# A change to a kernel

A Trainium2 kernel in raw Bass for eight cores. Each change is traced through the code before it is run; then its result is given, and at the end why.

## The inputs

From the reference program:

~~~python
kernel_name = 'mk_adaln_ffn_d2_seqx_r4_e9cbd0'
~~~

The reference program's inputs, by name, type and shape, before any split over the cores:

~~~text
x: float32 [64, 64, 1024]
cond_128: float32 [64, 128]
fside_S_0: float32 [64]
L0_cond_W0: float32 [128, 128]
L0_cond_b0: float32 [128]
L0_cond_W1: float32 [128, 128]
L0_cond_b1: float32 [128]
L0_cond_W2: float32 [128, 8]
L0_cond_b2: float32 [8]
L0_cond_weight: float32 [8, 64, 64, 1]
L0_cond_bias_k: float32 [8, 64]
L0_ffn_A: float32 [64, 16, 1024]
L0_ffn_B: float32 [64, 1024, 16]
L0_ffn_Wr: float32 [64, 1024]
L1_cond_weight: float32 [64, 16, 9]
L1_cond_c_weight: float32 [64, 128]
L1_ffn_qw: int32 [1024, 1024]
L1_ffn_sw: float32 []
L1_ffn_bias: float32 [1024]
~~~

## The kernel

This version passes the check below. Parts that the changes do not touch are left out, as marked.

~~~python
import numpy as np
import concourse.bass as bass
from concourse import mybir
from contextlib import ExitStack
NCORES = 8
def adaln_ffn_core(nc, x, xa, mlp, rowvec, mixk, wr, a1, an, b, q, conv_taps, sw, bias, out):
    f32, f32r, bf16, i32 = mybir.dt.float32, mybir.dt.float32r, mybir.dt.bfloat16, mybir.dt.int32
    ALU, ACT, AX = mybir.AluOpType, mybir.ActivationFunctionType, mybir.AxisListType
    P = 128
    T, _, L = x.shape
    NG, CG = 4, 16
    C = NG * CG
    BT = P // C
    NB = BT * T
    NK = rowvec.shape[1] - C - P - T
    ROWS = T * P
    E = HID = P
    LC = L // P
    KX = wr.shape[1] // LC
    JC = an.shape[0]
    R = JC * P // KX
    D = NO = L
    HALF = 512
    KH = JC // 2
    SCALING = 32.0 / R
    LOWEST = -3.4028234663852886e38
    PH = P // CG
    M = L // PH
    PAD = 4
    NQ = 2
    OG = C // NG
    assert M == P and PH * OG == P and BT == 2 and NB * C == ROWS == HALF and D == 2 * HALF and JC * P == 2 * HALF
    EMB, W0, B0, W1, B1, W2 = 0, NB, NB + HID, NB + HID + 1, NB + 2 * HID + 1, NB + 2 * HID + 2
    B2, FSIDE, SEL, OF = 0, NK, NK + C, NK + C + P
    WK = 0
    CW = WK + C * NK
    OWN = CW + C
    DIAG = OWN + BT
    BIAS_K = DIAG + NK
    BIAS_OWN = BIAS_K + P
    MIXK = BIAS_OWN + NK
    with ExitStack() as ctx:
        base = -(-nc.sbuf_base // 64) * 64
        SIZE = {f32: 4, f32r: 4, i32: 4, bf16: 2}
        free = [base]
        def sb(name, shape, dt=f32, at=free):
            size = SIZE[dt]
            for n in shape[1:]:
                size *= n
            here = at[0]
            at[0] += -(-size // 32) * 32
            return nc.alloc_sbuf_tensor_at(name, shape, dt, offset=here)
# ... lines 53 to 55 left out
        NRAW = 4
# ... lines 57 to 79 left out
        NLATE = 3
        early_at = [b_hi_end - NLATE * D * 4]
        early2_at = [b_lo_end - NLATE * D * 2]
# ... lines 83 to 114 left out
        wr_parts = sb("wr_parts", [P, LC, 2 * KX], f32r, xb_at)
        wr_raw = sb("wr_raw", [P, LC, KX], f32, xb_at)
# ... lines 117 to 121 left out
        bias_hi = sb("bias_hi", [P, T, P], f32r, stage_at)
        ones_r = sb("ones_r", [P, P], f32r, stage_at)
        assert stage_at[0] <= stage_end
        mlp_sb = sb("mlp_sb", [P, NB + 2 * HID + 2 + NK], f32, early_at)
        mixk_sb = sb("mixk_sb", [P, MIXK], f32, early_at)
        rowvec_sb = sb("rowvec_sb", [NB, NK + C + P + T], f32, early_at)
        h_mlp = sb("h_mlp", [HID, 2, NB], f32, early_at)
        ones = sb("ones", [P, P], f32, early_at)
        l_max = sb("l_max", [NB, 1], f32, early_at)
# ... lines 131 to 133 left out
        l_of = sb("l_of", [NB, T, NK], f32, early_at)
# ... lines 135 to 138 left out
        rsw = sb("rsw", [P, KX], f32, early_at)
# ... lines 140 to 148 left out
        e_inv = sb("e_inv", [P, T], f32, early2_at)
        gates = sb("gates", [P, T, P // KX, KX], f32, early2_at)
        ctx_own = sb("ctx_own", [NB, C], f32, early2_at)
        filler = sb("filler", [P, HALF], bf16, early2_at)
        assert early2_at[0] <= b_lo_end
        s_cut = prod[:, 0, :, :].rearrange("p c k -> p (c k)")[:, 0:T * KX].rearrange("p (t k) -> p t k", k=KX)
        s_rest = prod[:, 1, :, :].rearrange("p c k -> p (c k)")[:, 0:T * KX].rearrange("p (t k) -> p t k", k=KX)
        s_exp = prod[:, 0, :, :].rearrange("p c k -> p (c k)")[:, T * KX:2 * T * KX].rearrange("p (t k) -> p t k", k=KX)
        ctx_rows = nc.dram_tensor("ctx_rows", [NB, C], f32, kind="Internal").ap()
        x1_phases = nc.dram_tensor("x1_phases", [T, PH, P, M], f32, kind="Internal").ap()
        ps = ctx.enter_context(nc.psum_tensor("ps", [P, 8, HALF], f32))
        P0 = (0, 1, 2, 3)
        SC_T, SMALL, AGG_B = 4, 5, 7
        MLP, LOGITS, ATT, CTX = 0, 2 * NB, 2 * NB + NK, 2 * NB + (1 + T) * NK
        P1 = (6, 7, 0, 4)
        SC, RSW, G_T = 0, T * KX, 1
        MIX = ((2, 3, 4, 5), (6, 7, 0, 1), (6, 7, 0, 1), (6, 7, 0, 1))
        X1 = ((2, 3), (4, 5), (2, 3), (2, 3))
        X1_USER = (None, None, 0, 2)
        Z = (4, 6)
        Y = (0, 1)
        YCUT = [((0, HALF), (HALF, HALF))] * T
        def sem(name):
            return ctx.enter_context(nc.semaphore(name))
        mlp_in, rowvec_in, mixk_in = sem("mlp_in"), sem("rowvec_in"), sem("mixk_in")
        x_in = [sem(f"x_in{t}") for t in range(T)]
        wr_in, taps_in, bias_in = sem("wr_in"), sem("taps_in"), sem("bias_in")
        raw_in = [sem(f"raw_in{i}") for i in range(len(slots))]
        zeroed, consts, filler_sb = sem("zeroed"), sem("consts"), sem("filler_sb")
        hid_ps, hid_sb, logits_ps, att_ps = sem("hid_ps"), sem("hid_sb"), sem("logits_ps"), sem("att_ps")
        soft, soft_exp, l_of_sb, att_sb, att_own_sb = sem("soft"), sem("soft_exp"), sem("l_of_sb"), sem("att_sb"), sem("att_own_sb")
# ... lines 180 to 186 left out
        ctx_ps, ctx_sb, ctx_out, ctx_in = sem("ctx_ps"), sem("ctx_sb"), sem("ctx_out"), sem("ctx_in")
        b_own_step = sem("b_own_step")
        wr_hi_sb, wr_lo_sb, rsw_sb, rs_sb = sem("wr_hi_sb"), sem("wr_lo_sb"), sem("rsw_sb"), sem("rs_sb")
# ... lines 190 to 204 left out
        LOADS = [(("xa", 0), 4), (("xa", 1), 5), (("xa", 2), 6), (("xa", 3), 7), (("xa", 4), 8), (("xa", 5), 9),
# ... lines 206 to 211 left out
        ORDER = [load for load, _ in LOADS]
        SLOT = dict(LOADS)
        SOURCE = {"xa": xa, "a1": a1, "an": an, "b": b, "q": q}
        def users(which, n):
            place = ORDER.index((which, n))
            return [load for load in ORDER[:place] if SLOT[load] == SLOT[which, n]]
        def raw_of(which, n):
            return slots[SLOT[which, n]]
        def raw_arrived(which, n):
            return raw_in[SLOT[which, n]], 16 * (len(users(which, n)) + 1)
        def upper(plane):
            return plane.bitcast(bf16).rearrange("p (n two) -> p n two", two=2)[:, :, 1]
        def a_lo_of(c):
            return a_lo[:, c, :]
        def a1_raw(c):
            return raw_of("a1", c // 2)[:, c % 2 * HALF:(c % 2 + 1) * HALF]
        def pair(t, half):
            at = MIX[t][2 * half]
            return ps[:, at:at + 2, :].rearrange("p k n -> p (k n)").rearrange("p (c u n) -> p c u n", u=2, n=P)
        block = ctx.enter_context(nc.Block())
        @block.sync
        def _(sp):
            def raw_free(which, n):
                if which == "xa":
                    sp.wait_ge(x_lo_sb, n + 1)
                    sp.wait_ge(a0_lo_sb, n + 1)
                elif which == "a1":
                    sp.wait_ge(a1_lo_sb, 2 * n + 2)
                elif which == "an":
                    sp.wait_ge(rs_sb, n + 1)
                elif which == "b":
                    sp.wait_ge(b_lo_sb, n + 1)
                else:
                    sp.wait_ge(q_sb, n + 1)
            def load(which, n):
                if users(which, n):
                    raw_free(*users(which, n)[-1])
                slot = SLOT[which, n]
                dst = slots[slot][:, :]
                sp.dma_start(dst.bitcast(i32) if which == "q" else dst, SOURCE[which][n, :, :]).then_inc(raw_in[slot], 16)
            sp.dma_start(mlp_sb[:, :], mlp).then_inc(mlp_in, 16)
            load("xa", 0)
            sp.dma_start(rowvec_sb[:, :], rowvec).then_inc(rowvec_in, 16)
            load("xa", 1)
            load("xa", 2)
            sp.dma_start(mixk_sb[:, :], mixk).then_inc(mixk_in, 16)
            load("xa", 3)
            load("xa", 4)
            sp.dma_start(wr_raw[:, :, :].rearrange("p c k -> p (c k)"), wr).then_inc(wr_in, 16)
            for c in range(5, LC):
                load("xa", c)
# ... lines 263 to 266 left out
            for n in range(3):
                load("b", n)
            sp.wait_ge(ctx_sb, 1)
            sp.dma_start(ctx_rows, ctx_own[:, :]).then_inc(ctx_out, 16)
            for n in range(4, JC):
                load("an", n)
# ... lines 273 to 276 left out
            sp.dma_start(xb[:, 0, :], x[0, :, :]).then_inc(x_in[0], 16)
            sp.wait_ge(rsw_sb, 1)
            sp.wait_ge(agg_b_ps, 1)
            sp.dma_start(xb[:, 1, :], x[1, :, :]).then_inc(x_in[1], 16)
# ... lines 281 to 283 left out
            load("b", 7)
            sp.wait_ge(gates_sb, 1 + P // KX)
            sp.dma_start(xb[:, 3, :], x[3, :, :]).then_inc(x_in[3], 16)
            sp.dma_start(taps_raw[:, :, :, :].rearrange("p q g n -> p (q g n)"), conv_taps).then_inc(taps_in, 16)
            sp.dma_start(sw_bc[:, :], sw.broadcast_to([P, 1])).then_inc(bias_in, 16)
            sp.dma_start(bias_bc[:, :], bias.broadcast_to([P, NO])).then_inc(bias_in, 16)
            sp.dma_start(ctx_bc[:, :], ctx_rows.rearrange("(one b) o -> one (b o)", one=1)
                         .broadcast_to([P, NB * C])).then_inc(ctx_in, 16)
            for n in range(LC):
                load("q", n)
            def to_runs(t):
                sp.wait_ge(x1_ph_sb, 2 * (t + 1))
                sp.dma_start(x1_phases[t].rearrange("h r m -> r h m"), x1_ph[:, :, :]).then_inc(x1_phases_in[t], 16)
                if t == 0:
                    sp.wait_ge(runs_zeroed, 2)
                else:
                    sp.wait_ge(runs_lo_sb, BT * t)
                sp.wait_ge(x1_phases_in[t], 16)
                for lo, m0 in ((0, 1), (PAD, 0)):
                    sp.dma_start(runs[lo * CG:(lo + PAD) * CG, :, m0:m0 + M],
                                 x1_phases[t, PAD - lo:2 * PAD - lo, :, :].rearrange("h (c a) m -> (h c) a m", c=CG)).then_inc(runs_in[t], 16)
            def store(t):
                for h in range(2):
                    sp.wait_ge(y_sb, 2 * t + h + 1)
                    hs = slice(h * HALF, (h + 1) * HALF)
                    sp.dma_start(out[t, :, hs], xb[:, t, hs]).then_inc(y_out, 16)
# ... lines 310 to 315 left out
        def _(pool):
            pool.memset(ident[:, :], 0.0).then_inc(zeroed, 1)
            pool.wait_ge(zeroed, 1)
            pool.affine_select(out=ident[:, :], in_=ident[:, :], compare_op=ALU.not_equal, fill=1.0,
                               base=0, pattern=[[-1, P]], channel_multiplier=1).then_inc(consts, 1)
            pool.memset(ones[:, :], 1.0).then_inc(consts, 1)
            def add_bias(t):
                pool.wait_ge(x1_sb, 2 * (t + 1))
                pool.tensor_tensor(xb[:, t, :], xb[:, t, :], bias_bc[:, :], ALU.add).then_inc(x1_bias, 1)
            pool.wait_ge(mixk_in, 16)
            pool.wait_ge(att_own_sb, 2)
            pool.tensor_tensor(bias_terms[:, :, :], mixk_sb[:, BIAS_K:BIAS_K + P].unsqueeze(1).broadcast_to([P, T, P]),
                               att_own[:, :].unsqueeze(2).broadcast_to([P, T, P]), ALU.mult).then_inc(bias_terms_sb, 1)
            pool.wait_ge(bias_in, 32)
            for t in range(T):
                add_bias(t)
        @block.scalar
        def _(act):
            act.wait_ge(consts, 1)
            act.activation(warm[:, :], ident[:, 0:1], ACT.Gelu)
            act.wait_ge(mlp_in, 16)
            for n, at in enumerate((B0, B1)):
                act.wait_ge(hid_ps, n + 1)
                act.activation(h_mlp[:, n, :], ps[:, SMALL, MLP + n * NB:MLP + (n + 1) * NB], ACT.Gelu,
                               bias=mlp_sb[:, at:at + 1]).then_inc(hid_sb, 1)
            def xa_lead(c):
                act.wait_ge(*raw_arrived("xa", c))
                act.activation(x_hi[:, c, :], raw_of("xa", c)[:, 0:ROWS], ACT.Copy).then_inc(x_hi_sb, 1)
                if c >= 1:
                    act.activation(a_hi[:, c, :], raw_of("xa", c)[:, ROWS:ROWS + HALF], ACT.Copy).then_inc(a0_hi_sb, 1)
            def a_lead(c):
                if c < LC - 1:
                    act.wait_ge(step_ps, c + 1)
                else:
                    act.wait_ge(p_ps, T)
                act.wait_ge(*raw_arrived("a1", c // 2))
                act.activation(a_hi[:, c, :], a1_raw(c), ACT.Copy).then_inc(a1_hi_sb, 1)
            def row_sum(n):
                act.wait_ge(*raw_arrived("an", n))
                act.activation(raw_of("an", n)[:, :], raw_of("an", n)[:, :], ACT.Copy,
                               accum_out=rs_t[:, n:n + 1]).then_inc(rs_sb, 1)
            def p_lead(half, t):
                act.wait_ge(p_ps, T * half + t + 1)
                act.activation(p_hi[:, t, half * HALF:(half + 1) * HALF], ps[:, (P0, P1)[half][t], :],
                               ACT.Copy).then_inc(p_hi_sb, 1)
            def agg_lead(t):
                act.wait_ge(agg_w_sb, t + 1)
                act.activation(agg_hl[:, t, 0, :], agg_w[:, t, :], ACT.Copy).then_inc(agg_hi_sb, 1)
            def b_lead(n):
                act.wait_ge(*raw_arrived("b", n))
                if n == 0:
                    act.wait_ge(a1_lo_sb, LC)
                elif n <= 4:
                    act.wait_ge(rs_sb, n)
                if n >= JC - NLATE:
                    act.wait_ge(sc_ps, 1)
                act.activation(b_hi[:, n, :], raw_of("b", n)[:, :], ACT.Copy).then_inc(b_hi_sb, 1)
            def q_float(n):
                act.wait_ge(*raw_arrived("q", n))
                act.activation(q_hi[:, n, :], raw_of("q", n)[:, :].bitcast(i32), ACT.Copy).then_inc(q_sb, 1)
            def hg_lead(t, half):
                act.wait_ge(hg_sb, 2 * t + half + 1)
                act.activation(hg_hi[:, half * KH:(half + 1) * KH, t * P:(t + 1) * P], stage[:, half, :, :],
                               ACT.Copy).then_inc(hg_hi_sb, 1)
            def runs_lead(t):
                act.wait_ge(runs_in[t], 32)
                if t >= 1:
                    act.wait_ge(conv_ps, BT * t)
                for bt in range(BT):
                    gs = slice(bt * NG, (bt + 1) * NG)
                    act.activation(runs_hi[:, gs, :], runs[:, gs, :], ACT.Copy).then_inc(runs_hi_sb, 1)
            def z_lead(t):
                act.wait_ge(z_sb, BT * (t + 1))
                if t >= 2:
                    act.wait_ge(y_ps, 2 * (t - 1))
                for h in range(2):
                    hs = slice(h * PH // 2, (h + 1) * PH // 2)
                    act.activation(z_hi[t % 2][:, hs, :], z[:, hs, :], ACT.Copy).then_inc(z_hi_sb, 1)
            xa_lead(0)
            xa_lead(1)
            act.activation(warm[:, :], ident[:, 0:1], ACT.Exp)
            xa_lead(2)
            xa_lead(3)
            act.wait_ge(soft, 3)
            act.activation(l_exp[:, :], l_exp[:, :], ACT.Exp, accum_out=l_sum[:, :]).then_inc(soft_exp, 1)
            xa_lead(4)
            act.wait_ge(wr_in, 16)
            act.activation(wr_parts[:, :, 0:KX], wr_raw[:, :, :], ACT.Copy).then_inc(wr_hi_sb, 1)
            xa_lead(5)
            xa_lead(6)
            xa_lead(7)
            act.wait_ge(consts, 2)
            act.activation(ones_r[:, :], ones[:, :], ACT.Copy).then_inc(ones_r_sb, 1)
            a_lead(0)
            a_lead(1)
            a_lead(2)
            act.wait_ge(bias_terms_sb, 1)
            act.activation(bias_hi[:, :, :], bias_terms[:, :, :], ACT.Copy).then_inc(bias_hi_sb, 1)
            agg_lead(0)
            a_lead(3)
# ... lines 416 to 420 left out
            act.wait_ge(sc_t_ps, 1)
            act.activation(sc_t[:, :], ps[:, SC_T, :], ACT.Copy).then_inc(sc_t_sb, 1)
            a_lead(6)
            agg_lead(2)
# ... lines 425 to 431 left out
            act.wait_ge(agg_b_ps, 1)
            act.activation(agg_b[:, :, :].rearrange("p t n -> p (t n)"), ps[:, AGG_B, :], ACT.Copy).then_inc(agg_b_sb, 1)
            row_sum(3)
            b_lead(0)
# ... lines 436 to 478 left out
        def _(dve):
            dve.memset(filler[:, :], 1.0).then_inc(filler_sb, 1)
            def xa_rest(c):
                dve.wait_ge(x_hi_sb, c + 1)
                dve.tensor_tensor(x_lo[:, c, :], raw_of("xa", c)[:, 0:ROWS], x_hi[:, c, :].bitcast(f32),
                                  ALU.subtract).then_inc(x_lo_sb, 1)
                if c == 0:
                    dve.wait_ge(a0_first_sb, 1)
                else:
                    dve.wait_ge(a0_hi_sb, c)
                dve.tensor_tensor(a_lo_of(c), raw_of("xa", c)[:, ROWS:ROWS + HALF], a_hi[:, c, :].bitcast(f32),
                                  ALU.subtract).then_inc(a0_lo_sb, 1)
            def a_rest(c):
                dve.wait_ge(a1_hi_sb, c + 1)
                dve.tensor_tensor(a_lo_of(c), a1_raw(c), a_hi[:, c, :].bitcast(f32), ALU.subtract).then_inc(a1_lo_sb, 1)
            def mix_terms(t):
                kernels = mixk_sb[:, WK:WK + C * NK].rearrange("p (o k) -> p o k", k=NK)
                dve.tensor_tensor(prod[:, t % 2, :, :], kernels, att[:, t, :].unsqueeze(1).broadcast_to([P, C, NK]),
                                  ALU.mult).then_inc(mix_step, 1)
            def mix_sum(t):
                dve.wait_ge(mix_step, 2 * t + 1)
                dve.tensor_reduce(agg_sum[:, t % 2, :], prod[:, t % 2, :, :], AX.X, ALU.add).then_inc(mix_step, 1)
                dve.wait_ge(mix_step, 2 * t + 2)
                dve.tensor_tensor(agg_w[:, t, :].rearrange("p (c b g) -> p c b g", b=BT, g=NG),
                                  agg_sum[:, t % 2, :].rearrange("p (c g) -> p c g", g=NG).unsqueeze(2).broadcast_to([P, CG, BT, NG]),
                                  mixk_sb[:, OWN:OWN + BT].unsqueeze(1).unsqueeze(3).broadcast_to([P, CG, BT, NG]),
                                  ALU.mult).then_inc(agg_w_sb, 1)
            def agg_rest(t):
                dve.wait_ge(agg_hi_sb, t + 1)
                dve.tensor_tensor(agg_hl[:, t, 1, :], agg_w[:, t, :], agg_hl[:, t, 0, :].bitcast(f32),
                                  ALU.subtract).then_inc(agg_lo_sb, 1)
            def p_rest(half, t):
                ks = slice(half * HALF, (half + 1) * HALF)
                dve.wait_ge(p_hi_sb, T * half + t + 1)
                dve.tensor_tensor(p_lo[:, t, ks], ps[:, (P0, P1)[half][t], :], p_hi[:, t, ks].bitcast(f32),
                                  ALU.subtract).then_inc(p_lo_sb, 1)
# ... lines 515 to 528 left out
            def gated(t):
                ts = slice(t * P, (t + 1) * P)
                for half in range(2):
                    dve.wait_ge(h_sum, 2 * t + half + 1)
                    dve.tensor_tensor(stage[:, half, :, :], stage[:, half, :, :],
                                      g_t[:, ts].unsqueeze(1).broadcast_to([P, KH, P]), ALU.mult).then_inc(hg_sb, 1)
            def hg_rest(t):
                for half in range(2):
                    cs, ts = slice(half * KH, (half + 1) * KH), slice(t * P, (t + 1) * P)
                    dve.wait_ge(hg_hi_sb, 2 * t + half + 1)
                    dve.tensor_tensor(hg_lo[:, cs, ts], stage[:, half, :, :], hg_hi[:, cs, ts].bitcast(f32),
                                      ALU.subtract).then_inc(hg_lo_sb, 1)
            def b_rest(n):
                dve.wait_ge(b_hi_sb, n + 1)
                if n == JC - NLATE:
                    dve.wait_ge(g_t_ps, 1)
                dve.tensor_tensor(b_lo[:, n, :], raw_of("b", n)[:, :], b_hi[:, n, :].bitcast(f32),
                                  ALU.subtract).then_inc(b_lo_sb, 1)
            def x1_half(t, h):
                xs = xb[:, t, h * HALF:(h + 1) * HALF]
                dve.wait_ge(x1_ps, 2 * t + h + 1)
                dve.wait_ge(x_in[t], 16)
                if t >= 1 and h == 0:
                    dve.wait_ge(x1_phases_in[t - 1], 16)
                dve.scalar_tensor_tensor(out=x1_ph[:, :, h * HALF // PH:(h + 1) * HALF // PH].rearrange("p h m -> p m h"),
                                         in0=ps[:, X1[t][h], :].rearrange("p (m h) -> p m h", h=PH), scalar=SCALING,
                                         in1=xs.rearrange("p (m h) -> p m h", h=PH),
                                         op0=ALU.mult, op1=ALU.add).then_inc(x1_ph_sb, 1)
                dve.scalar_tensor_tensor(out=xs, in0=ps[:, X1[t][h], :], scalar=SCALING, in1=xs,
                                         op0=ALU.mult, op1=ALU.add).then_inc(x1_sb, 1)
            def runs_rest(t):
                for bt in range(BT):
                    gs = slice(bt * NG, (bt + 1) * NG)
                    dve.wait_ge(runs_hi_sb, BT * t + bt + 1)
                    dve.tensor_tensor(runs_lo[:, gs, :], runs[:, gs, :], runs_hi[:, gs, :].bitcast(f32),
                                      ALU.subtract).then_inc(runs_lo_sb, 1)
            def z_sum(t):
                for bt in range(BT):
# ... lines 567 to 573 left out
                    if t >= 1 and bt == 0:
                        dve.wait_ge(z_lo_sb, 2 * t)
                    dve.tensor_tensor(zs, parts[:, 0, :, :, :], add, ALU.add).then_inc(z_step, 1)
                    dve.wait_ge(z_step, n + 1)
                    dve.tensor_tensor(zs, parts[:, 1, :, :, :], zs, ALU.add).then_inc(z_sb, 1)
            def z_rest(t):
                for h in range(2):
                    hs = slice(h * PH // 2, (h + 1) * PH // 2)
                    dve.wait_ge(z_hi_sb, 2 * t + h + 1)
                    dve.tensor_tensor(z_lo[t % 2][:, hs, :], z[:, hs, :], z_hi[t % 2][:, hs, :].bitcast(f32),
                                      ALU.subtract).then_inc(z_lo_sb, 1)
            def result(t):
                dve.wait_ge(x1_bias, t + 1)
                for h in range(2):
                    xs = xb[:, t, h * HALF:(h + 1) * HALF]
                    dve.wait_ge(y_ps, 2 * t + h + 1)
                    dve.scalar_tensor_tensor(out=xs, in0=ps[:, Y[h], :], scalar=sw_bc[:, 0:1], in1=xs,
                                             op0=ALU.mult, op1=ALU.add).then_inc(y_sb, 1)
            dve.wait_ge(*raw_arrived("xa", 0))
            dve.tensor_copy(a_hi[:, 0, :], raw_of("xa", 0)[:, ROWS:ROWS + HALF]).then_inc(a0_first_sb, 1)
            xa_rest(0)
            dve.wait_ge(rowvec_in, 16)
            dve.wait_ge(logits_ps, 1)
            dve.tensor_tensor(l_exp[:, :], ps[0:NB, SMALL, LOGITS:LOGITS + NK], rowvec_sb[:, B2:B2 + NK], ALU.add).then_inc(soft, 1)
            dve.wait_ge(soft, 1)
            dve.tensor_reduce(l_max[:, :], l_exp[:, :], AX.X, ALU.max).then_inc(soft, 1)
            dve.wait_ge(soft, 2)
            dve.tensor_scalar(out=l_exp[:, :], in0=l_exp[:, :], scalar1=l_max[:, 0:1], scalar2=None,
                              op0=ALU.subtract).then_inc(soft, 1)
            xa_rest(1)
            xa_rest(2)
            xa_rest(3)
            dve.wait_ge(soft_exp, 1)
            dve.reciprocal(l_inv[:, :], l_sum[:, :]).then_inc(soft, 1)
            dve.wait_ge(soft, 4)
            dve.scalar_tensor_tensor(out=l_of[:, :, :], in0=l_exp[:, :].unsqueeze(1).broadcast_to([NB, T, NK]), scalar=l_inv[:, 0:1],
                                     in1=rowvec_sb[:, OF:OF + T].unsqueeze(2).broadcast_to([NB, T, NK]),
                                     op0=ALU.mult, op1=ALU.mult).then_inc(l_of_sb, 1)
            xa_rest(4)
            dve.wait_ge(wr_in, 16)
            dve.tensor_reduce(rsw[:, :], wr_raw[:, :, :].rearrange("p c k -> p k c"), AX.X, ALU.add).then_inc(rsw_sb, 1)
            dve.wait_ge(att_ps, 1)
            dve.tensor_copy(att[:, :, :], ps[:, SMALL, ATT:ATT + T * NK].rearrange("p (t k) -> p t k", k=NK)).then_inc(att_sb, 1)
            dve.wait_ge(mixk_in, 16)
            dve.wait_ge(att_sb, 1)
            dve.tensor_tensor(att_diag[:, :, :], att[:, :, :],
                              mixk_sb[:, DIAG:DIAG + NK].unsqueeze(1).broadcast_to([P, T, NK]), ALU.mult).then_inc(att_own_sb, 1)
            dve.tensor_tensor(b_own_terms[:, :, :], att[:, :, :],
                              mixk_sb[:, BIAS_OWN:BIAS_OWN + NK].unsqueeze(1).broadcast_to([P, T, NK]), ALU.mult).then_inc(b_own_step, 1)
            xa_rest(5)
            dve.wait_ge(att_own_sb, 1)
            dve.tensor_reduce(att_own[:, :], att_diag[:, :, :], AX.X, ALU.add).then_inc(att_own_sb, 1)
            dve.wait_ge(b_own_step, 1)
            dve.tensor_reduce(b_own[:, :], b_own_terms[:, :, :], AX.X, ALU.add).then_inc(b_own_step, 1)
            dve.wait_ge(wr_hi_sb, 1)
            dve.tensor_tensor(wr_parts[:, :, KX:2 * KX], wr_raw[:, :, :], wr_parts[:, :, 0:KX].bitcast(f32),
                              ALU.subtract).then_inc(wr_lo_sb, 1)
            dve.wait_ge(ctx_ps, 1)
            dve.tensor_tensor(ctx_own[:, :], ps[0:NB, SMALL, CTX:CTX + C], rowvec_sb[:, FSIDE:FSIDE + C], ALU.add).then_inc(ctx_sb, 1)
            xa_rest(6)
            mix_terms(0)
            xa_rest(7)
            mix_sum(0)
            mix_terms(1)
            a_rest(0)
            a_rest(1)
            agg_rest(0)
            mix_sum(1)
# ... lines 642 to 648 left out
            dve.wait_ge(bias_hi_sb, 1)
            dve.tensor_tensor(bias_lo[:, :, :], bias_terms[:, :, :], bias_hi[:, :, :].bitcast(f32), ALU.subtract).then_inc(bias_lo_sb, 1)
            mix_sum(3)
            a_rest(5)
            agg_rest(2)
            a_rest(6)
            dve.wait_ge(s_pre_ps, 1)
            dve.tensor_reduce(s_pre[:, :, :], ps[:, SC_T, :].rearrange("p (t u k) -> p t k u", u=2, k=KX), AX.X, ALU.add).then_inc(s_pre_sb, 1)
            a_rest(7)
            p_rest(0, 0)
# ... lines 659 to 665 left out
            dve.wait_ge(sc_ps, 1)
            dve.tensor_copy(rsw_all[:, :], ps[:, SMALL, RSW:RSW + KX]).then_inc(b_own_step, 1)
            dve.wait_ge(b_own_step, 3)
            for t in range(T):
# ... lines 670 to 724 left out
            dve.tensor_tensor(taps[:, :, :, 1, :], taps_raw[:, :, :, :], taps[:, :, :, 0, :].bitcast(f32),
                              ALU.subtract).then_inc(taps_lo_sb, 1)
            dve.wait_ge(taps_lo_sb, 1)
            dve.memset(runs[0:PAD * CG, :, 0:1], 0.0).then_inc(runs_zeroed, 1)
# ... lines 729 to 758 left out
        def _(pe):
            def keep_clock(n):
                for _ in range(n):
                    pe.matmul(ps[:, P1[0], :], filler[:, 0:P], filler[:, :], start=True, stop=True)
            def hidden_part(bank, c, t, part, first, final):
                w, v = (x_hi, x_lo, x_hi)[part], (a_hi[:, c, :], upper(a_hi[:, c, :]), a_lo_of(c))[part]
                w = w[:, c, t * P:(t + 1) * P]
                if part >= 1:
                    w = upper(w)
                return pe.matmul(ps[:, bank, :], w, v,
                                 start=(first and part == 0), stop=(final and part == 2))
            def step(c):
                steps(range(c, c + 1))
            def steps(chunks):
                for part, c in ((part, c) for part in range(3) for c in chunks):
                    if part == 0:
                        pe.wait_ge(x_hi_sb, c + 1)
                        if c == 0:
                            pe.wait_ge(a0_first_sb, 1)
                        else:
                            pe.wait_ge(a0_hi_sb, c)
                    elif part == 1:
                        pe.wait_ge(x_lo_sb, c + 1)
                    else:
                        pe.wait_ge(a0_lo_sb, c + 1)
                    for t in range(T):
                        last = hidden_part(P0[t], c, t, part, c == 0, c == LC - 1)
                        if c == LC - 1 and part == 2:
                            last.then_inc(p_ps, 1)
                    if c < LC - 1 and part == 2:
                        last.then_inc(step_ps, 1)
            def quarter_leads(t):
                for c in range(LC):
                    if t == 0:
                        pe.wait_ge(a1_hi_sb, c + 1)
                    hidden_part(P1[t], c, t, 0, c == 0, False)
            def quarter_rests(t):
                for c in range(LC):
                    if t == 0:
                        pe.wait_ge(a1_lo_sb, c + 1)
                    hidden_part(P1[t], c, t, 1, False, False)
                    last = hidden_part(P1[t], c, t, 2, False, c == LC - 1)
                last.then_inc(p_ps, 1)
            def scores_t(c):
                for part, v in enumerate((x_hi, x_lo)):
                    last = pe.matmul(ps[:, SC_T, :], wr_parts[:, c, :], v[:, c, :],
                                     start=(c == 0 and part == 0), stop=(c == LC - 1 and part == 1))
                if c == LC - 1:
                    last.then_inc(sc_t_ps, 1)
            def mixed(t):
                for odd in range(2):
                    at = odd * 2 * P
                    for n in range(odd, JC, 2):
                        pe.matmul(ps[:, MIX[t][n // 2], at:at + 2 * P], p_hi[:, t, n * P:(n + 1) * P],
                                  agg_hl[:, t, :, :].rearrange("p u n -> p (u n)"), start=True, stop=False)
                    for n in range(odd, JC, 2):
                        last = pe.matmul(ps[:, MIX[t][n // 2], at:at + P], p_lo[:, t, n * P:(n + 1) * P], upper(agg_hl[:, t, 0, :]),
                                         start=False, stop=True)
                        if odd == 1:
                            last.then_inc(h_ps, 1)
            def project_part(t, part, h, c):
                ts, hs = slice(t * P, (t + 1) * P), slice(h * HALF, (h + 1) * HALF)
                w = (hg_hi[:, c, ts], upper(hg_lo[:, c, ts]), upper(hg_hi[:, c, ts]))[part]
                v = (b_hi[:, c, hs], upper(b_hi[:, c, hs]), b_lo[:, c, hs])[part]
                return pe.matmul(ps[:, X1[t][h], :], w, v, start=(part == 0 and c == 0), stop=(part == 2 and c == JC - 1))
            def project_leads(t):
                for h in range(2):
                    if t >= 2:
                        pe.wait_ge(x1_sb, 2 * X1_USER[t] + h + 1)
                    for c in range(JC):
                        if h == 0 and c % KH == 0:
                            pe.wait_ge(hg_hi_sb, 2 * t + c // KH + 1)
                        if h == 0 and t == 0:
                            pe.wait_ge(b_hi_sb, c + 1)
                        project_part(t, 0, h, c)
            def project_rests(t):
                pe.wait_ge(hg_lo_sb, 2 * t + 2)
                for h in range(2):
                    for c in range(JC):
                        if h == 0 and t == 0:
                            pe.wait_ge(b_lo_sb, c + 1)
                        project_part(t, 1, h, c)
                        last = project_part(t, 2, h, c)
                    last.then_inc(x1_ps, 1)
# ... lines 843 to 878 left out
                                         start=False, stop=(c == LC - 1))
                    last.then_inc(y_ps, 1)
            pe.wait_ge(filler_sb, 1)
            keep_clock(5)
            pe.wait_ge(mlp_in, 16)
            pe.matmul(ps[:, SMALL, MLP:MLP + NB], mlp_sb[:, W0:W0 + HID], mlp_sb[:, EMB:EMB + NB], start=True, stop=True).then_inc(hid_ps, 1)
            keep_clock(1)
            pe.wait_ge(hid_sb, 1)
            pe.matmul(ps[:, SMALL, MLP + NB:MLP + 2 * NB], mlp_sb[:, W1:W1 + HID], h_mlp[:, 0, :], start=True, stop=True).then_inc(hid_ps, 1)
            keep_clock(2)
            pe.wait_ge(hid_sb, 2)
            pe.matmul(ps[0:NB, SMALL, LOGITS:LOGITS + NK], h_mlp[:, 1, :], mlp_sb[:, W2:W2 + NK], start=True, stop=True).then_inc(logits_ps, 1)
            keep_clock(4)
            step(0)
            step(1)
            steps(range(2, 4))
            pe.wait_ge(mixk_in, 16)
            pe.matmul(ps[0:NB, SMALL, CTX:CTX + C], mlp_sb[:, EMB:EMB + NB], mixk_sb[:, CW:CW + C], start=True, stop=True).then_inc(ctx_ps, 1)
            pe.wait_ge(rowvec_in, 16)
            pe.wait_ge(l_of_sb, 1)
            pe.matmul(ps[:, SMALL, ATT:ATT + T * NK], rowvec_sb[:, SEL:SEL + P], l_of[:, :, :].rearrange("p t k -> p (t k)"),
                      start=True, stop=True).then_inc(att_ps, 1)
            steps(range(4, 6))
            pe.wait_ge(wr_lo_sb, 1)
            for c in range(4):
                scores_t(c)
            step(6)
            for c in range(4, LC):
                pe.wait_ge(x_lo_sb, c + 1)
                scores_t(c)
# ... lines 909 to 918 left out
            pe.matmul(ps[:, AGG_B, :], ones_r[:, :], bias_lo[:, :, :].rearrange("p t n -> p (t n)"),
                      start=False, stop=True).then_inc(agg_b_ps, 1)
            quarter_leads(0)
            quarter_rests(0)
# ... lines 923 to 925 left out
            pe.wait_ge(att_sb, 1)
            pe.wait_ge(ctx_sb, 1)
            pe.wait_ge(rsw_sb, 1)
            pe.wait_ge(s_pre_sb, 1)
            pe.wait_ge(agg_w_sb, T)
# ... lines 931 to 942 left out
            quarter_rests(2)
            pe.wait_ge(gates_sb, 1 + P // KX)
            for t in range(T):
                last = pe.transpose(ps[:, G_T, t * P:(t + 1) * P], gates[:, t, :, :].rearrange("p u k -> p (u k)"), ident[:, :])
# ... lines 947 to 978 left out
def kernel(x, cond_128, fside_S_0, L0_cond_W0, L0_cond_b0, L0_cond_W1, L0_cond_b1, L0_cond_W2, L0_cond_b2,
# ... lines 980 to 983 left out
    P = 128
    x = np.asarray(x)
    batches, C, L = x.shape
    NB = batches // NCORES
    T = NB * C // P
    LC = L // P
    cond = np.asarray(cond_128)
    A, B, Wr, q = np.asarray(L0_ffn_A), np.asarray(L0_ffn_B), np.asarray(L0_ffn_Wr), np.asarray(L1_ffn_qw)
    KX, R, D = A.shape
    JC = KX * R // P
    NK = L0_cond_bias_k.shape[0]
    HALF = JC * P // 2
    an = A.transpose(1, 0, 2).reshape(JC * P, L)
    at = an.reshape(2, HALF, LC, P).transpose(0, 2, 3, 1)
    a1 = at[1].reshape(LC // 2, 2, P, HALF).transpose(0, 2, 1, 3).reshape(LC // 2, P, 2 * HALF)
    b = B.transpose(2, 0, 1).reshape(JC, P, D)
    wr = Wr.reshape(KX, LC, P).transpose(2, 1, 0).reshape(P, LC * KX)
    PH = L // P
    qt = q.reshape(q.shape[0], P, PH).transpose(2, 1, 0)
    w = np.asarray(L1_cond_weight)
    CO, CG, TAPS = w.shape
    NG, BT = C // CG, P // C
# ... lines 1006 to 1017 left out
    mixk = np.concatenate([wk, np.asarray(L1_cond_c_weight).T, own.reshape(P, BT), diag.reshape(P, NK),
                           bias_rows.reshape(P, P), bias_own], 1)
# ... lines 1020 to 1024 left out
        of[t, :, t] = 1
    rowvec = np.concatenate([np.tile(np.asarray(L0_cond_b2), (NB, 1)), np.tile(np.asarray(fside_S_0), (NB, 1)),
                             sel.reshape(NB, P), of.reshape(NB, T)], 1)
    padded = np.zeros((CO, CG, PH - 1 + 2 * PH), w.dtype)
    padded[:, :, PH - 1:PH - 1 + TAPS] = w
    p, s, h = np.arange(PH)[:, None, None], np.arange(2)[None, :, None], np.arange(PH)[None, None, :]
    bands = padded[:, :, s * PH + p - h + PH - 1].reshape(NG, CO // NG, CG, PH, 2, PH)
    bands = bands.transpose(3, 2, 4, 0, 5, 1).reshape(P, 2 * NG * P)
    shared = {"rowvec": rowvec, "mixk": mixk, "wr": wr, "a1": a1, "an": an.reshape(JC, P, L), "b": b, "q": qt,
              "conv_taps": bands, "sw": np.asarray(L1_ffn_sw).reshape(1, 1), "bias": np.asarray(L1_ffn_bias)[None, :]}
    shared = {name: np.ascontiguousarray(v) for name, v in shared.items()}
    inputs = []
    for core in range(NCORES):
        mine = slice(core * NB, (core + 1) * NB)
        mlp = np.concatenate([cond[mine].T, np.asarray(L0_cond_W0), np.asarray(L0_cond_b0)[:, None],
                              np.asarray(L0_cond_W1), np.asarray(L0_cond_b1)[:, None], np.asarray(L0_cond_W2)], 1)
        rows = x[mine].reshape(T, BT, NG, CG, L).transpose(0, 3, 1, 2, 4).reshape(T * P, L)
        xa = np.concatenate([rows.T.reshape(LC, P, T * P), at[0]], 2)
        inputs.append({"x": np.ascontiguousarray(rows.reshape(T, P, L)), "xa": np.ascontiguousarray(xa),
                       "mlp": np.ascontiguousarray(mlp), **shared})
    nc = bacc.Bacc("TRN2", target_bir_lowering=False)
    aps = {name: nc.dram_tensor(name, v.shape, mybir.dt.from_np(v.dtype), kind="ExternalInput").ap()
           for name, v in inputs[0].items()}
    out = nc.dram_tensor("out", (T, P, L), mybir.dt.float32, kind="ExternalOutput").ap()
    adaln_ffn_core(nc, out=out, **aps)
# ... lines 1050 to 1052 left out
~~~

## The check

Each version is built for the chip and then run in the instruction-level simulator with its race detector on. The run must end, and the outputs must be finite and agree with the reference within bounds. A version can fail by a data race, a semaphore race, a deadlock, NaN or inf, wrong values, a read of memory that it has not written, or a refusal by the build. The simulator fills memory that was never written with NaN and refuses most reads of bytes that still belong to an earlier tile.

## Change 1, to the kernel above

~~~diff
--- before.py
+++ after.py
@@ -3,7 +3,7 @@
 from concourse import mybir
 from contextlib import ExitStack
 NCORES = 8
-def adaln_ffn_core(nc, x, xa, mlp, rowvec, mixk, wr, a1, an, b, q, conv_taps, sw, bias, out):
+def adaln_ffn_core(nc, x, xa, params, wr, a1, an, b, q, conv_taps, sw, bias, out):
     f32, f32r, bf16, i32 = mybir.dt.float32, mybir.dt.float32r, mybir.dt.bfloat16, mybir.dt.int32
     ALU, ACT, AX = mybir.AluOpType, mybir.ActivationFunctionType, mybir.AxisListType
     P = 128
@@ -12,7 +12,7 @@
     C = NG * CG
     BT = P // C
     NB = BT * T
-    NK = rowvec.shape[1] - C - P - T
+    NK = (params.shape[1] - (NB + 2 * P + 2) - (C + BT + P) - (C + P + T)) // (C + 4)
     ROWS = T * P
     E = HID = P
     LC = L // P
@@ -39,6 +39,7 @@
     BIAS_K = DIAG + NK
     BIAS_OWN = BIAS_K + P
     MIXK = BIAS_OWN + NK
+    MLPK = W2 + NK
     with ExitStack() as ctx:
         base = -(-nc.sbuf_base // 64) * 64
         SIZE = {f32: 4, f32r: 4, i32: 4, bf16: 2}
@@ -122,9 +123,10 @@
         bias_hi = sb("bias_hi", [P, T, P], f32r, stage_at)
         ones_r = sb("ones_r", [P, P], f32r, stage_at)
         assert stage_at[0] <= stage_end
-        mlp_sb = sb("mlp_sb", [P, NB + 2 * HID + 2 + NK], f32, early_at)
-        mixk_sb = sb("mixk_sb", [P, MIXK], f32, early_at)
-        rowvec_sb = sb("rowvec_sb", [NB, NK + C + P + T], f32, early_at)
+        params_sb = sb("params_sb", [P, params.shape[1]], f32, early_at)
+        mlp_sb = params_sb[:, 0:MLPK]
+        mixk_sb = params_sb[:, MLPK:MLPK + MIXK]
+        rowvec_sb = params_sb[0:NB, MLPK + MIXK:]
         h_mlp = sb("h_mlp", [HID, 2, NB], f32, early_at)
         ones = sb("ones", [P, P], f32, early_at)
         l_max = sb("l_max", [NB, 1], f32, early_at)
@@ -149,7 +151,7 @@
         e_inv = sb("e_inv", [P, T], f32, early2_at)
         gates = sb("gates", [P, T, P // KX, KX], f32, early2_at)
         ctx_own = sb("ctx_own", [NB, C], f32, early2_at)
-        filler = sb("filler", [P, HALF], bf16, early2_at)
+        filler = sb("filler", [P, P], bf16, early2_at)
         assert early2_at[0] <= b_lo_end
         s_cut = prod[:, 0, :, :].rearrange("p c k -> p (c k)")[:, 0:T * KX].rearrange("p (t k) -> p t k", k=KX)
         s_rest = prod[:, 1, :, :].rearrange("p c k -> p (c k)")[:, 0:T * KX].rearrange("p (t k) -> p t k", k=KX)
@@ -170,7 +172,7 @@
         YCUT = [((0, HALF), (HALF, HALF))] * T
         def sem(name):
             return ctx.enter_context(nc.semaphore(name))
-        mlp_in, rowvec_in, mixk_in = sem("mlp_in"), sem("rowvec_in"), sem("mixk_in")
+        params_in = sem("params_in")
         x_in = [sem(f"x_in{t}") for t in range(T)]
         wr_in, taps_in, bias_in = sem("wr_in"), sem("taps_in"), sem("bias_in")
         raw_in = [sem(f"raw_in{i}") for i in range(len(slots))]
@@ -249,13 +251,11 @@
                 slot = SLOT[which, n]
                 dst = slots[slot][:, :]
                 sp.dma_start(dst.bitcast(i32) if which == "q" else dst, SOURCE[which][n, :, :]).then_inc(raw_in[slot], 16)
-            sp.dma_start(mlp_sb[:, :], mlp).then_inc(mlp_in, 16)
             load("xa", 0)
-            sp.dma_start(rowvec_sb[:, :], rowvec).then_inc(rowvec_in, 16)
             load("xa", 1)
             load("xa", 2)
-            sp.dma_start(mixk_sb[:, :], mixk).then_inc(mixk_in, 16)
             load("xa", 3)
+            sp.dma_start(params_sb[:, :], params).then_inc(params_in, 16)
             load("xa", 4)
             sp.dma_start(wr_raw[:, :, :].rearrange("p c k -> p (c k)"), wr).then_inc(wr_in, 16)
             for c in range(5, LC):
@@ -322,7 +322,7 @@
             def add_bias(t):
                 pool.wait_ge(x1_sb, 2 * (t + 1))
                 pool.tensor_tensor(xb[:, t, :], xb[:, t, :], bias_bc[:, :], ALU.add).then_inc(x1_bias, 1)
-            pool.wait_ge(mixk_in, 16)
+            pool.wait_ge(params_in, 16)
             pool.wait_ge(att_own_sb, 2)
             pool.tensor_tensor(bias_terms[:, :, :], mixk_sb[:, BIAS_K:BIAS_K + P].unsqueeze(1).broadcast_to([P, T, P]),
                                att_own[:, :].unsqueeze(2).broadcast_to([P, T, P]), ALU.mult).then_inc(bias_terms_sb, 1)
@@ -333,8 +333,8 @@
         def _(act):
             act.wait_ge(consts, 1)
             act.activation(warm[:, :], ident[:, 0:1], ACT.Gelu)
-            act.wait_ge(mlp_in, 16)
-            for n, at in enumerate((B0, B1)):
+            def gelu(n):
+                at = (B0, B1)[n]
                 act.wait_ge(hid_ps, n + 1)
                 act.activation(h_mlp[:, n, :], ps[:, SMALL, MLP + n * NB:MLP + (n + 1) * NB], ACT.Gelu,
                                bias=mlp_sb[:, at:at + 1]).then_inc(hid_sb, 1)
@@ -391,18 +391,18 @@
                 for h in range(2):
                     hs = slice(h * PH // 2, (h + 1) * PH // 2)
                     act.activation(z_hi[t % 2][:, hs, :], z[:, hs, :], ACT.Copy).then_inc(z_hi_sb, 1)
-            xa_lead(0)
-            xa_lead(1)
+            for c in range(5):
+                xa_lead(c)
+            act.wait_ge(params_in, 16)
+            gelu(0)
+            xa_lead(5)
+            act.wait_ge(wr_in, 16)
+            act.activation(wr_parts[:, :, 0:KX], wr_raw[:, :, :], ACT.Copy).then_inc(wr_hi_sb, 1)
+            gelu(1)
+            xa_lead(6)
             act.activation(warm[:, :], ident[:, 0:1], ACT.Exp)
-            xa_lead(2)
-            xa_lead(3)
             act.wait_ge(soft, 3)
             act.activation(l_exp[:, :], l_exp[:, :], ACT.Exp, accum_out=l_sum[:, :]).then_inc(soft_exp, 1)
-            xa_lead(4)
-            act.wait_ge(wr_in, 16)
-            act.activation(wr_parts[:, :, 0:KX], wr_raw[:, :, :], ACT.Copy).then_inc(wr_hi_sb, 1)
-            xa_lead(5)
-            xa_lead(6)
             xa_lead(7)
             act.wait_ge(consts, 2)
             act.activation(ones_r[:, :], ones[:, :], ACT.Copy).then_inc(ones_r_sb, 1)
@@ -591,8 +591,15 @@
                                              op0=ALU.mult, op1=ALU.add).then_inc(y_sb, 1)
             dve.wait_ge(*raw_arrived("xa", 0))
             dve.tensor_copy(a_hi[:, 0, :], raw_of("xa", 0)[:, ROWS:ROWS + HALF]).then_inc(a0_first_sb, 1)
-            xa_rest(0)
-            dve.wait_ge(rowvec_in, 16)
+            for c in range(6):
+                xa_rest(c)
+            dve.wait_ge(wr_hi_sb, 1)
+            dve.tensor_tensor(wr_parts[:, :, KX:2 * KX], wr_raw[:, :, :], wr_parts[:, :, 0:KX].bitcast(f32),
+                              ALU.subtract).then_inc(wr_lo_sb, 1)
+            dve.wait_ge(wr_in, 16)
+            dve.tensor_reduce(rsw[:, :], wr_raw[:, :, :].rearrange("p c k -> p k c"), AX.X, ALU.add).then_inc(rsw_sb, 1)
+            xa_rest(6)
+            dve.wait_ge(params_in, 16)
             dve.wait_ge(logits_ps, 1)
             dve.tensor_tensor(l_exp[:, :], ps[0:NB, SMALL, LOGITS:LOGITS + NK], rowvec_sb[:, B2:B2 + NK], ALU.add).then_inc(soft, 1)
             dve.wait_ge(soft, 1)
@@ -600,42 +607,30 @@
             dve.wait_ge(soft, 2)
             dve.tensor_scalar(out=l_exp[:, :], in0=l_exp[:, :], scalar1=l_max[:, 0:1], scalar2=None,
                               op0=ALU.subtract).then_inc(soft, 1)
-            xa_rest(1)
-            xa_rest(2)
-            xa_rest(3)
+            dve.wait_ge(ctx_ps, 1)
+            dve.tensor_tensor(ctx_own[:, :], ps[0:NB, SMALL, CTX:CTX + C], rowvec_sb[:, FSIDE:FSIDE + C], ALU.add).then_inc(ctx_sb, 1)
             dve.wait_ge(soft_exp, 1)
             dve.reciprocal(l_inv[:, :], l_sum[:, :]).then_inc(soft, 1)
             dve.wait_ge(soft, 4)
             dve.scalar_tensor_tensor(out=l_of[:, :, :], in0=l_exp[:, :].unsqueeze(1).broadcast_to([NB, T, NK]), scalar=l_inv[:, 0:1],
                                      in1=rowvec_sb[:, OF:OF + T].unsqueeze(2).broadcast_to([NB, T, NK]),
                                      op0=ALU.mult, op1=ALU.mult).then_inc(l_of_sb, 1)
-            xa_rest(4)
-            dve.wait_ge(wr_in, 16)
-            dve.tensor_reduce(rsw[:, :], wr_raw[:, :, :].rearrange("p c k -> p k c"), AX.X, ALU.add).then_inc(rsw_sb, 1)
+            xa_rest(7)
             dve.wait_ge(att_ps, 1)
             dve.tensor_copy(att[:, :, :], ps[:, SMALL, ATT:ATT + T * NK].rearrange("p (t k) -> p t k", k=NK)).then_inc(att_sb, 1)
-            dve.wait_ge(mixk_in, 16)
             dve.wait_ge(att_sb, 1)
             dve.tensor_tensor(att_diag[:, :, :], att[:, :, :],
                               mixk_sb[:, DIAG:DIAG + NK].unsqueeze(1).broadcast_to([P, T, NK]), ALU.mult).then_inc(att_own_sb, 1)
             dve.tensor_tensor(b_own_terms[:, :, :], att[:, :, :],
                               mixk_sb[:, BIAS_OWN:BIAS_OWN + NK].unsqueeze(1).broadcast_to([P, T, NK]), ALU.mult).then_inc(b_own_step, 1)
-            xa_rest(5)
             dve.wait_ge(att_own_sb, 1)
             dve.tensor_reduce(att_own[:, :], att_diag[:, :, :], AX.X, ALU.add).then_inc(att_own_sb, 1)
             dve.wait_ge(b_own_step, 1)
             dve.tensor_reduce(b_own[:, :], b_own_terms[:, :, :], AX.X, ALU.add).then_inc(b_own_step, 1)
-            dve.wait_ge(wr_hi_sb, 1)
-            dve.tensor_tensor(wr_parts[:, :, KX:2 * KX], wr_raw[:, :, :], wr_parts[:, :, 0:KX].bitcast(f32),
-                              ALU.subtract).then_inc(wr_lo_sb, 1)
-            dve.wait_ge(ctx_ps, 1)
-            dve.tensor_tensor(ctx_own[:, :], ps[0:NB, SMALL, CTX:CTX + C], rowvec_sb[:, FSIDE:FSIDE + C], ALU.add).then_inc(ctx_sb, 1)
-            xa_rest(6)
             mix_terms(0)
-            xa_rest(7)
+            a_rest(0)
             mix_sum(0)
             mix_terms(1)
-            a_rest(0)
             a_rest(1)
             agg_rest(0)
             mix_sum(1)
@@ -759,7 +754,7 @@
         def _(pe):
             def keep_clock(n):
                 for _ in range(n):
-                    pe.matmul(ps[:, P1[0], :], filler[:, 0:P], filler[:, :], start=True, stop=True)
+                    pe.matmul(ps[:, P1[0], :], filler[:, :], filler[:, :].unsqueeze(1).broadcast_to([P, T, P]), start=True, stop=True)
             def hidden_part(bank, c, t, part, first, final):
                 w, v = (x_hi, x_lo, x_hi)[part], (a_hi[:, c, :], upper(a_hi[:, c, :]), a_lo_of(c))[part]
                 w = w[:, c, t * P:(t + 1) * P]
@@ -879,29 +874,26 @@
                                          start=False, stop=(c == LC - 1))
                     last.then_inc(y_ps, 1)
             pe.wait_ge(filler_sb, 1)
-            keep_clock(5)
-            pe.wait_ge(mlp_in, 16)
+            keep_clock(12)
+            step(0)
+            step(1)
+            step(2)
+            step(3)
+            pe.wait_ge(params_in, 16)
             pe.matmul(ps[:, SMALL, MLP:MLP + NB], mlp_sb[:, W0:W0 + HID], mlp_sb[:, EMB:EMB + NB], start=True, stop=True).then_inc(hid_ps, 1)
-            keep_clock(1)
+            step(4)
             pe.wait_ge(hid_sb, 1)
             pe.matmul(ps[:, SMALL, MLP + NB:MLP + 2 * NB], mlp_sb[:, W1:W1 + HID], h_mlp[:, 0, :], start=True, stop=True).then_inc(hid_ps, 1)
-            keep_clock(2)
+            step(5)
             pe.wait_ge(hid_sb, 2)
             pe.matmul(ps[0:NB, SMALL, LOGITS:LOGITS + NK], h_mlp[:, 1, :], mlp_sb[:, W2:W2 + NK], start=True, stop=True).then_inc(logits_ps, 1)
-            keep_clock(4)
-            step(0)
-            step(1)
-            steps(range(2, 4))
-            pe.wait_ge(mixk_in, 16)
             pe.matmul(ps[0:NB, SMALL, CTX:CTX + C], mlp_sb[:, EMB:EMB + NB], mixk_sb[:, CW:CW + C], start=True, stop=True).then_inc(ctx_ps, 1)
-            pe.wait_ge(rowvec_in, 16)
+            pe.wait_ge(wr_lo_sb, 1)
+            for c in range(4):
+                scores_t(c)
             pe.wait_ge(l_of_sb, 1)
             pe.matmul(ps[:, SMALL, ATT:ATT + T * NK], rowvec_sb[:, SEL:SEL + P], l_of[:, :, :].rearrange("p t k -> p (t k)"),
                       start=True, stop=True).then_inc(att_ps, 1)
-            steps(range(4, 6))
-            pe.wait_ge(wr_lo_sb, 1)
-            for c in range(4):
-                scores_t(c)
             step(6)
             for c in range(4, LC):
                 pe.wait_ge(x_lo_sb, c + 1)
@@ -1025,12 +1017,13 @@
         of[t, :, t] = 1
     rowvec = np.concatenate([np.tile(np.asarray(L0_cond_b2), (NB, 1)), np.tile(np.asarray(fside_S_0), (NB, 1)),
                              sel.reshape(NB, P), of.reshape(NB, T)], 1)
+    rowvec = np.concatenate([rowvec, np.zeros((P - NB, rowvec.shape[1]), np.float32)], 0)
     padded = np.zeros((CO, CG, PH - 1 + 2 * PH), w.dtype)
     padded[:, :, PH - 1:PH - 1 + TAPS] = w
     p, s, h = np.arange(PH)[:, None, None], np.arange(2)[None, :, None], np.arange(PH)[None, None, :]
     bands = padded[:, :, s * PH + p - h + PH - 1].reshape(NG, CO // NG, CG, PH, 2, PH)
     bands = bands.transpose(3, 2, 4, 0, 5, 1).reshape(P, 2 * NG * P)
-    shared = {"rowvec": rowvec, "mixk": mixk, "wr": wr, "a1": a1, "an": an.reshape(JC, P, L), "b": b, "q": qt,
+    shared = {"wr": wr, "a1": a1, "an": an.reshape(JC, P, L), "b": b, "q": qt,
               "conv_taps": bands, "sw": np.asarray(L1_ffn_sw).reshape(1, 1), "bias": np.asarray(L1_ffn_bias)[None, :]}
     shared = {name: np.ascontiguousarray(v) for name, v in shared.items()}
     inputs = []
@@ -1041,7 +1034,7 @@
         rows = x[mine].reshape(T, BT, NG, CG, L).transpose(0, 3, 1, 2, 4).reshape(T * P, L)
         xa = np.concatenate([rows.T.reshape(LC, P, T * P), at[0]], 2)
         inputs.append({"x": np.ascontiguousarray(rows.reshape(T, P, L)), "xa": np.ascontiguousarray(xa),
-                       "mlp": np.ascontiguousarray(mlp), **shared})
+                       "params": np.ascontiguousarray(np.concatenate([mlp, mixk, rowvec], 1)), **shared})
     nc = bacc.Bacc("TRN2", target_bir_lowering=False)
     aps = {name: nc.dram_tensor(name, v.shape, mybir.dt.from_np(v.dtype), kind="ExternalInput").ap()
            for name, v in inputs[0].items()}
~~~

### Trace

1. Hunks in diff order.
- Signature: `mlp, rowvec, mixk` become `params`; `NK` is derived from its width; `MLPK = W2 + NK` is new.
- SBUF: one `params_sb`, with three views under the old names. `filler` shrinks to [128,128].
- Semaphores: `params_in` replaces three.
- SP: one params load between `xa` 3 and `xa` 4.
- Pool: waits on `params_in`.
- ACT: `gelu(0)`, `gelu(1)`, the wr copy and the Exp are moved among `xa_lead(0..7)`.
- DVE: `xa_rest(0..7)`, the wr work, softmax, `ctx_own`, att and `a_rest(0)` are reordered.
- PE: 12 clock fillers with a broadcast operand; steps 0–5 interleave with the MLP matmuls; LOGITS and CTX become neighbours; `scores_t(0..3)` comes before ATT.
- Host: `rowvec` is padded to 128 rows; mlp, mixk and rowvec are concatenated.

2. Is the width arithmetic right? With NB=8, P=128, C=64, T=4, BT=2, mlp is 8+256+2+NK = 266+NK columns. `MIXK` is 64NK+64+2+NK+128+NK = 66NK+194. rowvec is NK+64+128+4 = NK+196. The sum is 68NK+656. The new formula subtracts 266, 194 and 196, which is 656, and divides by 68, giving NK. The views start at 0, at `MLPK` = 266+NK and at `MLPK + MIXK`, in the host's order `[mlp, mixk, rowvec]`. Rows 0:NB of the padded rowvec are the old ones. The region does not grow, since three roundings to 32 bytes become one. This closes.

3. Does every reader of params wait? ACT has `act.wait_ge(params_in, 16)` before `gelu(0)`. PE waits before the first MLP matmul, DVE before the `l_exp` add and so before every `mixk_sb` and `rowvec_sb` read after it, and Pool before `bias_terms`. One DMA increments the semaphore, to exactly 16. This closes.

4. Is the filler operand legal? `filler[:, :].unsqueeze(1).broadcast_to([P, T, P])` streams 4·128 = 512 bf16 elements with a step of 0 in the middle dim. The output `ps[:, 6, :]` has 512 fp32, one bank. Partitions are dim 0 of both operands. The memset is waited for by `pe.wait_ge(filler_sb, 1)`. The counts agree. The Trainium skill does not say whether a builder compares the rank of output and moving operand, so a small risk remains.

5. Can the new order deadlock?
- ACT runs leads 0..4, then needs `hid_ps` 1. PE gives it after step(3), which needs `x_lo_sb` 4 and `a0_lo_sb` 4. DVE gives those in `xa_rest(3)`, from leads already issued.
- ACT then does lead 5 and the wr copy, and `gelu(1)` needs `hid_ps` 2. PE gives it after step(4), which needs `xa_rest(4)`, and `hid_sb` 1. Both are available.
- DVE passes `xa_rest(5)` after lead 5 (`x_hi_sb` 6, `a0_hi_sb` 5), then `wr_hi_sb` 1, with no dependence on `gelu(1)`.
- PE does step(5), then needs `hid_sb` 2 for logits. ACT does lead 6 and waits for `soft` 3. DVE does `xa_rest(6)`, gets `logits_ps` 1 and brings `soft` to 3.
- DVE needs `ctx_ps` 1, which PE issues straight after logits, and `soft_exp` 1 from ACT. `l_of_sb` follows. PE has passed `wr_lo_sb` and `scores_t(0..3)` (`x_lo_sb` is at least 6 by step(5)) and issues ATT.
- `xa_rest(7)` needs lead 7, which follows the Exp. It comes before the `att_ps` wait, so `scores_t(7)` gets `x_lo_sb` 8.
The chain has no cycle. `load` of a reused slot waits only on earlier rests, which all progress.

6. Does `a_rest(0)`, moved ahead of `mix_sum(0)`, overwrite live data? It waits for `a1_hi_sb` 1. `a_lead(0)` waits for `step_ps` 1, which step(0)'s last matmul raises after reading `a_lo` chunk 0. `mix_step` still goes 1 (terms 0), 2 (sum 0), 3 (terms 1), so the waits 1, 2 and 3 of `mix_sum` hold.

7. Are the wr buffers ordered? wr_lo waits for `wr_hi_sb`, which ACT raises after `wr_in` 16. rsw only reads `wr_raw`, after DVE's own `wr_in` wait. The reload of `xb[:, 1, :]` waits for `rsw_sb` and `agg_b_ps`. The latter follows scores, hence `wr_lo_sb`. The waits before `xb[:, 0, :]` are left out, so no claim is made there.

8. Bank 5 (`SMALL`) carries MLP, LOGITS, ATT and CTX, so each PE write is set against each reader.
- Hidden 0 is written, and `gelu(0)` reads it. Hidden 1 waits for `hid_sb` 1: ordered.
- LOGITS waits for `hid_sb` 2, after `gelu(1)`: ordered.
- CTX: the line after `.then_inc(logits_ps, 1)` is `pe.matmul(ps[0:NB, SMALL, CTX:CTX + C], ...)`, with no wait between.
- DVE: `dve.wait_ge(logits_ps, 1)` and then `tensor_tensor(l_exp, ps[0:NB, SMALL, LOGITS:...])`. Its wait on `ctx_ps` comes three instructions later.
Does anything order the LOGITS read against the CTX write?

9. From DVE to PE: the last waits PE passed before CTX are `hid_sb` 2 and those of step(5), `x_lo_sb` 6 and `a0_lo_sb` 6. All precede the LOGITS read. From PE to DVE: the waits before the read are the raw, `x_hi_sb`, `a0_first_sb`, `a0_hi_sb`, `wr_hi_sb`, `wr_in`, `params_in` and `logits_ps` 1 ones. None follows CTX. Neither direction is ordered.

10. Before the change, `steps(range(2, 4))` stood between them. Its wait for `x_lo_sb` 4 needed `xa_rest(3)`, issued on DVE after the LOGITS read and the `soft` waits, so CTX came after the read. The move removed that cover.

11. Do the accesses really meet? The columns are disjoint (LOGITS from 16, CTX from 16+5NK), so the bytes do not overlap. Both touch partitions 0–7 of bank 5, one quadrant. The Trainium skill's PSUM page says that a TensorE write and a VectorE read of one bank and quadrant at once raise PSUM_COLLISION whatever the columns, and that guarding goes by bank and quadrant. In usual timing DVE is held by `xa_rest(6)`, behind ACT's lead 6, for about a microsecond after `gelu(1)`, so CTX would mostly finish first. That is timing, not an order. A detector that works on ordering reports it; one that needs overlap in time would not.

12. The rest of bank 5: ATT waits for `l_of_sb`, which DVE raises after its LOGITS and CTX reads have been issued. The `l_of` chain covers the LOGITS read through `soft`. The CTX read precedes it in DVE's strict FIFO, and the later bank 5 writes wait for `ctx_sb`. ATT is read after `att_ps`.

13. Weighing: sizes, DMA waits, counts and liveness close. The one open fault is the CTX matmul against the DVE read of LOGITS in bank 5, unordered both ways on every schedule, though an actual overlap is only possible. A lesser risk is the broadcast filler operand at the build. The forecast is a PSUM bank conflict reported as a data race, with a fair chance of passing if only overlapping bytes or times count.

Verdict before the run: it fails with a data race (chance of passing: 36 in 100).

### Result

The version failed with a data race.

~~~text
PsumBankConflict: PSUM bank conflict (core 0): DVE READ(ps) and the earlier PE WRITE(ps) both use PSUM bank 5, partitions 0-31, and nothing orders them: the earlier instruction is PE instruction #88 and engine DVE is only synchronized with PE instructions through #87.
Prior Instruction I-1005 :  PE Matmult out=[dt.float32@ps_set+2616:[[4096, 8], [1, 64]]] in=[dt.float32@params_sb_104_set+786:[[1200, 128], [1, 64]], dt.float32@params_sb_104_set:[[1200, 128], [1, 8]]] start_tensor_calc=True stop_tensor_calc=True tile_size=(128, 32) tile_position=(0, 0)  update:S[ctx_ps]++1
Current Instruction I-519 : DVE TensorTensor wait:S[logits_ps]>=1 out=[dt.float32@l_exp_110_set:[[8, 8], [1, 8]]] in=[dt.float32@ps_set+2576:[[4096, 8], [1, 8]], dt.float32@params_sb_104_set+996:[[1200, 8], [1, 8]]] op=AluOpType.add  update:S[soft]++1
~~~

## Trying a fix

Steps 8 to 10 found it: PE #88, I-1005, is the CTX matmul; #87 is LOGITS; I-519 is the DVE read of LOGITS, in bank 5, partitions 0-31. DVE must wait for `ctx_ps` before that read, which holds back no PE matmul before `scores_t`.

~~~diff
--- before.py
+++ after.py
@@ -602,4 +602,5 @@
             dve.wait_ge(params_in, 16)
             dve.wait_ge(logits_ps, 1)
+            dve.wait_ge(ctx_ps, 1)
             dve.tensor_tensor(l_exp[:, :], ps[0:NB, SMALL, LOGITS:LOGITS + NK], rowvec_sb[:, B2:B2 + NK], ALU.add).then_inc(soft, 1)
             dve.wait_ge(soft, 1)
@@ -608,5 +609,4 @@
             dve.tensor_scalar(out=l_exp[:, :], in0=l_exp[:, :], scalar1=l_max[:, 0:1], scalar2=None,
                               op0=ALU.subtract).then_inc(soft, 1)
-            dve.wait_ge(ctx_ps, 1)
             dve.tensor_tensor(ctx_own[:, :], ps[0:NB, SMALL, CTX:CTX + C], rowvec_sb[:, FSIDE:FSIDE + C], ALU.add).then_inc(ctx_sb, 1)
             dve.wait_ge(soft_exp, 1)
~~~

With `ctx_ps` at 1, the CTX write is complete before either DVE read of bank 5. The moved wait changes no count and adds no cycle, because CTX follows LOGITS on PE and waits for nothing from DVE. ATT still waits for `l_of_sb`, raised after both reads in DVE order. The remaining risk is another conflict in the left-out lines, such as the reload of `xb[:, 0, :]`, that the first report hid. Chance of passing: 88 in 100.

The patched version passed the check.

The run confirms that waiting for `ctx_ps` before the LOGITS read clears the report; the patched version was not run on a chip. It cures the fault, and gives up only the start of the softmax reads before CTX is done. `pe.wait_ge(soft, 1)` before CTX would be another place, not run. "waits for nothing from DVE" is false: PE reaches CTX only after `x_lo_sb` 6 and `a0_lo_sb` 6, raised earlier by `xa_rest(5)`. The reload of `xb[:, 0, :]` is printed; waits before it are left out.

## Why change 1 failed

The Trainium skill's PSUM page gives the rule: two engines are kept apart per bank and 32-partition quadrant, even on disjoint columns. In the passing kernel the waits of `step(1)` and `steps(range(2, 4))` did this, since they needed `xa_rest` calls that DVE issues after the LOGITS read.

A chip can be harmed when the two overlap: the page reports PSUM_COLLISION and wrong reads. Whether they would overlap here is not run.

The trace in hindsight. The forecast was right, and for the true cause. Steps 8 to 10 decided it. One side remark is false: step 5 says that a `load` of a reused slot waits only on earlier rests, but `raw_free` waits for `rs_sb`, raised by ACT's `row_sum`, after an `an` load, and for `q_sb` after a `q` load. The verdict does not rest on it.

Step 11's "about a microsecond" is a guess. If step(5) makes PE late, DVE may already stand at `logits_ps` when CTX starts (not run).

The result settles step 11's doubt: the check goes by ordering over bank and quadrant, not by shared bytes. It also settles step 4's: the broadcast filler operand builds, and the patched version keeps it. Step 12's reliance on DVE's queue order for the CTX read before ATT also stands, since the patched version passes with `l_of_sb` as ATT's own wait. Step 7 rightly left the unseen waits before `xb[:, 0, :]` open.

To carry over. When a change moves matmuls that share a PSUM bank and quadrant, or the work between them, check that the other engine's read of the first result is ordered against the second write, before it or after it, whatever the columns. List the waits of the work that used to stand between them.
